# A change to a kernel

A Trainium2 kernel in raw Bass. Each change is traced through the code before it is run; then its result is given, and at the end why.

## The inputs

From the reference program:

~~~python
kernel_name = 'mk_flamingo_gated_d1_seqx_r4_7b5037'
~~~

The reference program's inputs, by name, type and shape:

~~~text
x: float32 [8, 512, 256]
ctx_1024: float32 [8, 512, 256]
g_xattn: float32 [1]
g_ffn: float32 [1]
L0_ffn_qweights: int32 [6, 256, 256]
L0_ffn_scales: float32 [6, 256, 16]
L0_ffn_biases: float32 [6, 256]
L0_ffn_lora_a: float32 [6, 32, 256]
L0_ffn_lora_b: float32 [6, 256, 32]
L0_ffn_ln_gamma: float32 [3, 256]
L0_ffn_ln_beta: float32 [3, 256]
~~~

## The kernel

This version passes the check below.

~~~python
from contextlib import ExitStack
import numpy as np
import concourse.bass as bass
from concourse import mybir
from concourse.alu_op_type import AluOpType as ALU
F32 = mybir.dt.float32
BF16 = mybir.dt.bfloat16
I32 = mybir.dt.int32
F32R = mybir.dt.float32r
ACT = mybir.ActivationFunctionType
B, S, D = 8, 512, 256
HEADS, HD = 16, 16
P = 128
T = S // P
NF = D // P
C = 64
NC = P // C
HH = HEADS // NF
SLOTS = 2
PAIRS = B // SLOTS
UNITS = SLOTS * T
PAIR_W = 2 * HD
BLOCKS = 3
LORA_ROWS = 3
LAYERS = 2 * BLOCKS
RANK = 32
GROUP = 16
QUERY_TILES = 4
BIAS_ROWS = 65
LN_EPS = 1e-5
LN_PASSES = BLOCKS + 1
C_ID, C_DIAG, C_PICK, C_CAUSAL, C_END = 0, P, 2 * P, 3 * P, 3 * P + C
def build(nc, x_d, ctx_d, gates_d, q_d, scale_d, bias_d, la_d, lbt_d, vec_d, const_d, tab_d, out_d):
    es = ExitStack()
    with es:
        def sb(name, shape, dt=F32):
            return es.enter_context(nc.sbuf_tensor(name, shape, dt))
        def before(name, shape):
            with nc.sbuf_tensor(name, shape, F32) as t:
                return t
        def sem(name):
            return es.enter_context(nc.semaphore(name))
        def per_slot(name):
            return [sem(f"{name}{s}") for s in range(SLOTS)]
        const = sb("const", [P, C_END])
        ident = const[:, C_ID:C_ID + P]
        diag16 = const[:, C_DIAG:C_DIAG + P]
        pick = const[:, C_PICK:C_PICK + P].rearrange("p (c n) -> p c n", c=NC)
        causal = const[:, C_CAUSAL:C_CAUSAL + C]
        tab = sb("tab", [P, T, 4, D])
        vec = sb("vec", [P, 3, BLOCKS, NF])
        gate = sb("gate", [P, 2])
        tanh_gate = sb("tanh_gate", [P, 2])
        minus_half = sb("minus_half", [P, T])
        w1 = sb("w1", [P, BLOCKS, NF, D])
        w2_hi = sb("w2_hi", [P, BLOCKS, NF, D], F32R)
        w2 = before("w2", [P, BLOCKS, NF, D])
        w2_lo = sb("w2_lo", [P, BLOCKS, NF, D], F32R)
        def weight(l):
            return w1[:, l // 2] if l % 2 == 0 else w2[:, l // 2]
        ones = sb("ones", [P, P], BF16)
        bias_rows = sb("bias_rows", [P, BLOCKS, D], BF16)
        x = sb("x", [P, SLOTS, T, D])
        ctx = sb("ctx", [P, SLOTS, T, D])
        v_chunk = sb("v_chunk", [P, SLOTS, T, HEADS, NC, HD])
        qr = sb("qr", [P, QUERY_TILES, D])
        kr = sb("kr", [P, SLOTS, T, D])
        q_prod = sb("q_prod", [P, 2, 2, D])
        k_prod = sb("k_prod", [P, 2, 2, D])
        qT = sb("qT", [P, SLOTS, NF, S])
        kT = sb("kT", [P, SLOTS, NF, S])
        q_wide = sb("q_wide", [P, SLOTS, NF, HH, S])
        u_exact = sb("u_exact", [P, NF, S])
        bias_h = u_exact[0:BIAS_ROWS].rearrange("p f n -> p (f n)")[:, 0:BLOCKS * D // 2].bitcast(BF16).rearrange(
            "p (b d) -> p b d", b=BLOCKS)
        intra = u_exact[:, 0].rearrange("p (b g n) -> p b g n", b=2, g=HEADS // 4)
        xstat = sb("xstat", [P, SLOTS, T, 6])
        xsum, minus_mean, xdiff = sb("xsum", [P, SLOTS, T]), sb("minus_mean", [P, SLOTS, T]), sb("xdiff", [P, SLOTS, T])
        xm2, xd2 = sb("xm2", [P, SLOTS, T]), sb("xd2", [P, SLOTS, T])
        xve = sb("xve", [P, SLOTS, T])
        row_gate = sb("row_gate", [P, SLOTS, T])
        xrs = sb("xrs", [P, SLOTS, T])
        st = sb("st", [P, SLOTS, 2, 2, 6])
        mv = sb("mv", [P, SLOTS, 2, 2, 2])
        ve = sb("ve", [P, SLOTS, 2, 2])
        nm = sb("nm", [P, SLOTS, 2, 2])
        nm2 = sb("nm2", [P, SLOTS, 2, 2])
        rs = sb("rs", [P, SLOTS, 2, 2])
        nb = sb("nb", [P, SLOTS, 2, 2])
        x1 = sb("x1", [P, SLOTS, T, D])
        zn = sb("zn", [P, SLOTS, T, D])
        shared = before("shared", [P, 4 * NF * S])
        state = shared[:, 0:2 * NF * S].rearrange("p (s r f n) -> p s r f n", s=SLOTS, r=4, f=NF)
        sT = shared[:, 2 * NF * S:3 * NF * S].rearrange("p (b h n) -> p b h n", b=2, h=HH)
        u_hi, u_lo = sb("u_hi", [P, NF, S], F32R), sb("u_lo", [P, NF, S], F32R)
        hT = [sb(f"h{s}", [P, NF, S]) for s in range(SLOTS - 1, -1, -1)][::-1]
        q_int = x1[:, :, :, :].rearrange("p s t d -> p (s t) d").bitcast(I32)
        q_int2 = zn[:, 0, :, :].bitcast(I32)
        bias_f = zn[0:BIAS_ROWS, 1, 0:BLOCKS, :]
        w_scale = shared[:, 0:NF * LAYERS * D].rearrange("p (k o) -> p k o", k=NF)
        la = shared[:, LAYERS * NF * D:(LAYERS * NF + 2) * D].rearrange("p (j o) -> p j o", j=2)
        lbt = shared[:, (LAYERS * NF + 2) * D:(LAYERS * NF + 4) * D].rearrange("p (j o) -> p j o", j=2)
        bank = [es.enter_context(nc.psum_tensor(f"bank{i}", [P, 512], F32)) for i in range(8)]
        const_in, vec_in, gate_in = sem("const_in"), sem("vec_in"), sem("gate_in")
        tab_in = [sem(f"tab_in{i}") for i in range(T // 2)]
        q_in, scale_in, lora_in, bias_in = sem("q_in"), sem("scale_in"), sem("lora_in"), sem("bias_in")
        x_in, ctx_in, wide_in = per_slot("x_in"), per_slot("ctx_in"), per_slot("wide_in")
        zn_moved = sem("zn_moved")
        v_zero, v_ready, wide_zero, ones_set, half_set = sem("v_zero"), sem("v_ready"), sem("wide_zero"), sem("ones_set"), sem("half_set")
        gate_tanh = sem("gate_tanh")
        bias_rounded, bias_rest, bias_set = sem("bias_rounded"), sem("bias_rest"), sem("bias_set")
        w_deq, w_scaled, lora_ps, w_ready = sem("w_deq"), sem("w_scaled"), sem("lora_ps"), sem("w_ready")
        x_stat, x_sum, x_mean, x_var = sem("x_stat"), sem("x_sum"), sem("x_mean"), sem("x_var")
        x_ve, x_rs, rg_ready = sem("x_ve"), sem("x_rs"), sem("rg_ready")
        q_mul, q_ready, k_mul, k_ready = sem("q_mul"), sem("q_ready"), sem("k_mul"), sem("k_ready")
        q_centred = sem("q_centred")
        t_ps, t_ev = sem("t_ps"), sem("t_ev")
        score_ps, score_ev = sem("score_ps"), sem("score_ev")
        state_ps, state_ev = sem("state_ps"), sem("state_ev")
        intra_ps, intra_ev = sem("intra_ps"), sem("intra_ev")
        tok_ps, x1_ready = sem("tok_ps"), sem("x1_ready")
        ln_st, ln_mv, ln_ve, ln_rs, ln_nb = sem("ln_st"), sem("ln_mv"), sem("ln_ve"), sem("ln_rs"), sem("ln_nb")
        zn_ready = sem("zn_ready")
        h_ps, h_ev_act, h_ev_dve = sem("h_ps"), sem("h_ev_act"), sem("h_ev_dve")
        y1_ps, z_ps, y2_ps, h_res = sem("y1_ps"), sem("z_ps"), sem("y2_ps"), sem("h_res")
        u_gelu = sem("u_gelu")
        u_lo_ready = [sem(f"u_lo_ready{f}") for f in range(NF)]
        w2_round, w2_rest = sem("w2_round"), sem("w2_rest")
        o_ps, o_ev = sem("o_ps"), sem("o_ev")
        x_v = x_d.rearrange("b (t p) d -> b p t d", p=P)
        ctx_v = ctx_d.rearrange("b (t p) d -> b p t d", p=P)
        out_v = out_d.rearrange("b (t p) d -> b p t d", p=P)
        def ln_event(k, s, d):
            return (k * SLOTS + s) * 2 + d
        LN_EVENTS = LN_PASSES * SLOTS * 2
        block = es.enter_context(nc.Block())
        @block.sync
        def _(sp):
            def load_x(p, s):
                sp.dma_start(x[:, s], x_v[SLOTS * p + s]).then_inc(x_in[s], 16)
            def load_ctx(p, s):
                sp.dma_start(ctx[:, s], ctx_v[SLOTS * p + s]).then_inc(ctx_in[s], 16)
            def load_tables(i):
                sp.dma_start(tab[:, 2 * i:2 * i + 2], tab_d[:, 2 * i:2 * i + 2]).then_inc(tab_in[i], 16)
            def spread_queries(p, s):
                sp.wait_ge(t_ev, 2 * UNITS * p + 2 * T * (s + 1))
                for h in range(HH):
                    rows = slice(h * HD, (h + 1) * HD)
                    sp.dma_start(q_wide[rows, s, :, h, :], qT[rows, s]).then_inc(wide_in[s], 16)
            def pair(p, more):
                if more:
                    for s in range(SLOTS):
                        sp.wait_ge(x1_ready, UNITS * p + T * (s + 1))
                        load_x(p + 1, s)
                        load_ctx(p + 1, s)
                    for s in range(SLOTS):
                        spread_queries(p + 1, s)
                for s in range(SLOTS):
                    sp.wait_ge(o_ev, 2 * SLOTS * p + 2 * (s + 1))
                    sp.dma_start(out_v[SLOTS * p + s], zn[:, s]).then_inc(zn_moved, 16)
            load_x(0, 0)
            load_tables(0)
            load_ctx(0, 0)
            load_tables(1)
            load_x(0, 1)
            load_ctx(0, 1)
            sp.dma_start(q_int, q_d[:, 0:8, :]).then_inc(q_in, 16)
            sp.dma_start(q_int2, q_d[:, 8:12, :]).then_inc(zn_moved, 16)
            groups = P // GROUP
            for k in range(NF):
                sp.dma_start(w_scale[:, k, :],
                             scale_d[k * groups:(k + 1) * groups].unsqueeze(1).broadcast_to([groups, GROUP, LAYERS * D])
                             ).then_inc(scale_in, 16)
            for s in range(SLOTS):
                sp.wait_ge(wide_zero, s + 1)
                spread_queries(0, s)
            with sp.Fori(0, PAIRS - 1) as p:
                pair(p, True)
            pair(PAIRS - 1, False)
            sp.wait_ge(zn_moved, 16 + 16 * SLOTS * PAIRS)
        @block.gpsimd
        def _(pool):
            def prepare_k(p, s, t):
                n = UNITS * p + T * s + t
                pool.wait_ge(ctx_in[s], 16 * p + 16)
                pool.tensor_tensor(k_prod[:, t % 2], ctx[:, s, t, :].unsqueeze(1).broadcast_to([P, 2, D]),
                                   tab[:, t, 2:4, :], ALU.mult).then_inc(k_mul, 1)
                pool.wait_ge(k_mul, n + 1)
                pairs = k_prod[:, t % 2].rearrange("p a (i r) -> p a i r", r=2)
                pool.tensor_tensor(kr[:, s, t, :].rearrange("p (i r) -> p i r", r=2), pairs[:, 0],
                                   pairs[:, 1, :, ::-1], ALU.add).then_inc(k_ready, 1)
            def prepare_q(p, s, t):
                n = UNITS * p + T * s + t
                u = T * s + t
                centred = qr[:, u % QUERY_TILES, :]
                pool.wait_ge(q_centred, n - UNITS + 1)
                pool.tensor_tensor(q_prod[:, t % 2], centred.unsqueeze(1).broadcast_to([P, 2, D]),
                                   tab[:, t, 0:2, :], ALU.mult).then_inc(q_mul, 1)
                pool.wait_ge(q_mul, n + 1)
                pairs = q_prod[:, t % 2].rearrange("p a (i r) -> p a i r", r=2)
                pool.tensor_tensor(centred.rearrange("p (i r) -> p i r", r=2), pairs[:, 0],
                                   pairs[:, 1, :, ::-1], ALU.add).then_inc(q_ready, 1)
            def gate_rows(p, s):
                pool.wait_ge(x_ve, SLOTS * p + s + 1)
                pool.tensor_tensor(xrs[:, s, :], xve[:, s, :], minus_half[:, :], ALU.pow).then_inc(x_rs, 1)
                pool.wait_ge(x_rs, SLOTS * p + s + 1)
                pool.tensor_tensor(row_gate[:, s, :], xrs[:, s, :], tanh_gate[:, 0:1].broadcast_to([P, T]),
                                   ALU.mult).then_inc(rg_ready, 1)
            def inverse_std(p, e):
                s, d = e // 2 % SLOTS, e % 2
                n = LN_EVENTS * p + e
                pool.wait_ge(ln_ve, 2 * n + 2)
                pool.tensor_tensor(rs[:, s, d], ve[:, s, d], minus_half[:, 0:2], ALU.pow).then_inc(ln_rs, 1)
                pool.wait_ge(ln_rs, n + 1)
                pool.tensor_tensor(nb[:, s, d], nm[:, s, d], rs[:, s, d], ALU.mult).then_inc(ln_nb, 1)
            def u_rest(p, blk, s):
                n = (BLOCKS * p + blk) * SLOTS + s
                pool.wait_ge(u_gelu, 2 * NF * n + 4)
                pool.tensor_tensor(u_lo[:, 1], u_exact[:, 1], u_hi[:, 1].bitcast(F32),
                                   ALU.subtract).then_inc(u_lo_ready[1], 1)
            def pair(p, more):
                for d in range(2):
                    inverse_std(p, ln_event(0, 0, d))
                for t in range(T - 1) if more else []:
                    prepare_k(p + 1, 0, t)
                for d in range(2):
                    inverse_std(p, ln_event(0, 1, d))
                    if more and d == 0:
                        prepare_k(p + 1, 0, T - 1)
                for blk in range(BLOCKS):
                    for s in range(SLOTS):
                        inverse_std(p, ln_event(blk + 1, s, 0))
                        if s == 1:
                            u_rest(p, blk, 0)
                        elif blk >= 1:
                            u_rest(p, blk - 1, 1)
                        inverse_std(p, ln_event(blk + 1, s, 1))
                        what, slot, t0 = ((prepare_q, 0, 0), (prepare_q, 0, 2), (prepare_k, 1, 0), (prepare_q, 1, 0),
                                          (prepare_k, 1, 2), (prepare_q, 1, 2))[SLOTS * blk + s]
                        for t in (t0, t0 + 1) if more else ():
                            what(p + 1, slot, t)
                for s in range(SLOTS) if more else []:
                    gate_rows(p + 1, s)
            pool.memset(minus_half[:, :], -0.5).then_inc(half_set, 1)
            pool.memset(ones[:, :], 1.0).then_inc(ones_set, 1)
            pool.memset(q_wide[:, 0].rearrange("p f h s -> p (f h s)"), 0.0).then_inc(wide_zero, 1)
            for s in range(SLOTS):
                for t in range(T):
                    pool.wait_ge(tab_in[t // 2], 16)
                    prepare_k(0, s, t)
                    if s == 1 and t % 2 == 1:
                        pool.wait_ge(bias_set, t // 2 + 2)
                        pool.tensor_tensor(bias_f, bias_f, bias_h[:, :, :], ALU.subtract).then_inc(bias_rest, 1)
            pool.wait_ge(half_set, 1)
            pool.wait_ge(gate_tanh, 1)
            for s in range(SLOTS):
                gate_rows(0, s)
            pool.memset(q_wide[:, 1].rearrange("p f h s -> p (f h s)"), 0.0).then_inc(wide_zero, 1)
            for b in range(BLOCKS):
                pool.wait_ge(w2_round, b + 1)
                pool.tensor_tensor(w2_lo[:, b], w2[:, b], w2_hi[:, b].bitcast(F32), ALU.subtract).then_inc(w2_rest, 1)
            with pool.Fori(0, PAIRS - 1) as p:
                pair(p, True)
            pair(PAIRS - 1, False)
        @block.scalar
        def _(act):
            act.dma_start(const[:, :], const_d).then_inc(const_in, 16)
            act.dma_start(bias_f, bias_d.partition_broadcast(BIAS_ROWS)).then_inc(bias_in, 16)
            act.dma_start(la[0:LORA_ROWS * RANK], la_d).then_inc(lora_in, 16)
            act.dma_start(lbt[0:LORA_ROWS * RANK], lbt_d).then_inc(lora_in, 16)
            act.dma_start(gate[:, :], gates_d.partition_broadcast(P)).then_inc(gate_in, 16)
            act.dma_start(vec[:, :, :, :], vec_d).then_inc(vec_in, 16)
            def normalise(p, e, src):
                s, d = e // 2 % SLOTS, e % 2
                act.wait_ge(ln_nb, LN_EVENTS * p + e + 1)
                for i in range(2):
                    act.activation(zn[:, s, 2 * d + i, :], src(s, d, i), ACT.Identity,
                                   bias=nb[:, s, d, i:i + 1], scale=rs[:, s, d, i:i + 1]).then_inc(zn_ready, 1)
            def from_x1(s, d, i):
                return x1[:, s, 2 * d + i, :]
            def from_y1(s, d, i):
                return bank[2 * s + d][:, i * D:(i + 1) * D]
            def evacuate_intra(p, u):
                act.wait_ge(intra_ps, 2 * UNITS * p + 2 * u + 2)
                if u >= 2:
                    act.wait_ge(tok_ps, UNITS * p + u - 1)
                act.activation(intra[:, u % 2].rearrange("p g n -> p (g n)"), bank[2 + u % 2][:, 0:256],
                               ACT.Copy).then_inc(intra_ev, 1)
            def spread_values(p, s, chunks=range(NC)):
                act.wait_ge(ctx_in[s], 16 * p + 16)
                for c in chunks:
                    rows = slice(c * C, (c + 1) * C)
                    act.activation(v_chunk[rows, s, :, :, c, :].rearrange("p t h e -> p (t h) e"),
                                   ctx[rows, s].rearrange("p t (h e) -> p (t h) e", e=HD),
                                   ACT.Copy).then_inc(v_ready, 1)
            def gelu(p, blk, s):
                n = (BLOCKS * p + blk) * SLOTS + s
                act.wait_ge(z_ps, n + 1)
                for dst in (u_hi, u_exact):
                    for f in range(NF):
                        act.activation(dst[:, f, :], bank[4 + 2 * s + f][:, :], ACT.Gelu,
                                       bias=vec[:, 1, blk, f:f + 1], scale=vec[:, 0, blk, f:f + 1]).then_inc(u_gelu, 1)
            def evacuate_qk(p, u, src):
                s, t = u // T, u % T
                act.wait_ge(t_ps, UNITS * p + u + 1)
                halves = src[:, :].rearrange("p (a n) -> p a n", a=4)
                cols = slice(t * P, (t + 1) * P)
                act.activation(qT[:, s, :, cols], halves[:, 0:NF], ACT.Copy).then_inc(t_ev, 1)
                act.activation(kT[:, s, :, cols], halves[:, NF:2 * NF], ACT.Copy).then_inc(t_ev, 1)
            def centre_queries(p, s, t):
                n = UNITS * p + T * s + t
                act.wait_ge(x_mean, UNITS // 2 * p + T // 2 * s + t // 2 + 1)
                act.wait_ge(t_ps, n + 2 - QUERY_TILES)
                for i in range(t, t + 2):
                    act.activation(qr[:, (T * s + i) % QUERY_TILES, :], x[:, s, i, :], ACT.Identity,
                                   bias=minus_mean[:, s, i:i + 1], scale=1.0).then_inc(q_centred, 1)
            def evacuate_h(p, s, f):
                act.wait_ge(h_ps, 3 * p + (f + 1 if s == 0 else 3))
                act.activation(hT[s][:, f, :], bank[6][:, :], ACT.Copy).then_inc(h_ev_act, 1)
            def pair(p, more):
                for u in range(UNITS):
                    evacuate_intra(p, u)
                    if u == T:
                        act.wait_ge(zn_moved, 16 + 16 * SLOTS * p)
                        for d in range(2):
                            normalise(p, ln_event(0, 0, d), from_x1)
                    if T < u < T + 1 + NF:
                        evacuate_h(p, 0, u - T - 1)
                normalise(p, ln_event(0, 1, 0), from_x1)
                if more:
                    centre_queries(p + 1, 0, 0)
                normalise(p, ln_event(0, 1, 1), from_x1)
                normalise(p, ln_event(1, 0, 0), from_y1)
                evacuate_h(p, 1, 0)
                normalise(p, ln_event(1, 0, 1), from_y1)
                for blk in range(BLOCKS):
                    for s in range(SLOTS):
                        e = SLOTS * blk + s
                        gelu(p, blk, s)
                        if blk + s < BLOCKS:
                            normalise(p, ln_event(blk + 1 + s, 1 - s, 0), from_y1)
                            if more and e in (0, 2, 3):
                                centre_queries(p + 1, *{0: (0, 2), 2: (1, 0), 3: (1, 2)}[e])
                            if more and e in (1, 4):
                                spread_values(p + 1, 0, range(e // 4, e // 4 + 1))
                            normalise(p, ln_event(blk + 1 + s, 1 - s, 1), from_y1)
                        if more and e in (1, 2):
                            for j in range(2):
                                evacuate_qk(p + 1, 2 * (e - 1) + j, bank[4 + 2 * s + j])
                for u in range(T, UNITS) if more else []:
                    evacuate_qk(p + 1, u, bank[u % 2])
                    if u == T + 1:
                        spread_values(p + 1, 1)
            act.wait_ge(const_in, 16)
            act.activation(v_chunk[:, :, :, :, :, :].rearrange("p s t h c e -> p (s t h c) e"),
                           const[:, 0:HD].unsqueeze(1).broadcast_to([P, SLOTS * T * HEADS * NC, HD]),
                           ACT.Copy, scale=0.0).then_inc(v_zero, 1)
            act.wait_ge(gate_in, 16)
            act.activation(tanh_gate[:, :], gate[:, :], ACT.Tanh).then_inc(gate_tanh, 1)
            act.wait_ge(v_zero, 1)
            spread_values(0, 0)
            def bias_part(j):
                act.activation(bias_h[:, :, :], bias_f, ACT.Copy).then_inc(bias_rounded, 1)
                act.wait_ge(bias_rounded, j + 1)
                act.activation(bias_rows[32 * j:32 * j + 1], bias_h[32 * j:32 * j + 1], ACT.Copy).then_inc(bias_set, 1)
            act.wait_ge(bias_in, 16)
            act.wait_ge(bias_set, 1)
            for u in range(UNITS):
                evacuate_qk(0, u, bank[6 + u % 2])
                if u in (1, 3, 7):
                    j = (u - 1) // 2 if u < 7 else 2
                    if j > 0:
                        act.wait_ge(bias_rest, j)
                    bias_part(j)
                if u == T - 1:
                    act.wait_ge(q_in, 16)
                    act.wait_ge(zn_moved, 16)
                    for l in range(LAYERS):
                        src = q_int[:, 2 * l:2 * l + 2, :] if l < 4 else q_int2[:, 2 * l - 8:2 * l - 6, :]
                        act.activation(weight(l), src, ACT.Copy, bias=-1.0, scale=1.0 / 7.5).then_inc(w_deq, 1)
                    spread_values(0, 1)
            act.wait_ge(w_ready, LAYERS)
            for b in range(BLOCKS):
                act.activation(w2_hi[:, b], w2[:, b], ACT.Copy).then_inc(w2_round, 1)
            act.wait_ge(vec_in, 16)
            with act.Fori(0, PAIRS - 1) as p:
                pair(p, True)
            pair(PAIRS - 1, False)
        @block.vector
        def _(dve):
            def x_statistics(p, s, t):
                n = UNITS * p + T * s + t
                m = UNITS // 2 * p + T // 2 * s + t // 2
                two = slice(t, t + 2)
                dve.wait_ge(x_in[s], 16 * p + 16)
                for i in range(t, t + 2):
                    dve.bn_stats(xstat[:, s, i, :], x[:, s, i, :]).then_inc(x_stat, 1)
                dve.wait_ge(x_stat, n + 2)
                dve.tensor_tensor(xsum[:, s, two], xstat[:, s, two, 1], xstat[:, s, two, 4],
                                  ALU.add).then_inc(x_sum, 1)
                dve.wait_ge(x_sum, m + 1)
                dve.tensor_scalar(minus_mean[:, s, two], xsum[:, s, two], -0.5, None, ALU.mult).then_inc(x_mean, 1)
                if t == T - 2:
                    b = SLOTS * p + s
                    dve.tensor_tensor(xdiff[:, s, :], xstat[:, s, :, 1], xstat[:, s, :, 4],
                                      ALU.subtract).then_inc(x_var, 1)
                    dve.scalar_tensor_tensor(xm2[:, s, :], xstat[:, s, :, 2], D * LN_EPS, xstat[:, s, :, 5],
                                             ALU.add, ALU.add).then_inc(x_var, 1)
                    dve.wait_ge(x_var, 3 * b + 2)
                    dve.scalar_tensor_tensor(xd2[:, s, :], xdiff[:, s, :], 0.25, xdiff[:, s, :],
                                             ALU.mult, ALU.mult).then_inc(x_var, 1)
                    dve.wait_ge(x_var, 3 * b + 3)
                    dve.scalar_tensor_tensor(xve[:, s, :], xm2[:, s, :], 1.0 / D, xd2[:, s, :],
                                             ALU.mult, ALU.add).then_inc(x_ve, 1)
            def prepare_first_q(s, t):
                dve.wait_ge(x_mean, T // 2 * s + t // 2 + 1)
                for i in range(t, t + 2):
                    dve.scalar_tensor_tensor(q_prod[:, i % 2], x[:, s, i, :].unsqueeze(1).broadcast_to([P, 2, D]),
                                             minus_mean[:, s, i:i + 1], tab[:, i, 0:2, :], ALU.add,
                                             ALU.mult).then_inc(q_mul, 1)
                for i in range(t, t + 2):
                    u = T * s + i
                    dve.wait_ge(q_mul, u + 1)
                    if u >= QUERY_TILES:
                        dve.wait_ge(t_ps, u - QUERY_TILES + 1)
                    pairs = q_prod[:, i % 2].rearrange("p a (i r) -> p a i r", r=2)
                    dve.tensor_tensor(qr[:, u % QUERY_TILES, :].rearrange("p (i r) -> p i r", r=2), pairs[:, 0],
                                      pairs[:, 1, :, ::-1], ALU.add).then_inc(q_ready, 1)
            def statistics(p, e, src, todo=range(2)):
                s, d = e // 2 % SLOTS, e % 2
                m = LN_EVENTS * p + e
                n = 2 * m
                for i in todo:
                    dve.bn_stats(st[:, s, d, i, :], src(s, d, i)).then_inc(ln_st, 1)
                if 1 not in todo:
                    return
                dve.wait_ge(ln_st, n + 2)
                dve.scalar_tensor_tensor(nm2[:, s, d], st[:, s, d, :, 1], -1.0, st[:, s, d, :, 4],
                                         ALU.mult, ALU.subtract).then_inc(ln_mv, 1)
                for i in range(2):
                    dve.bn_aggr(mv[:, s, d, i, :], st[:, s, d, i, :]).then_inc(ln_mv, 1)
                dve.wait_ge(ln_mv, 3 * m + 3)
                dve.tensor_scalar(ve[:, s, d], mv[:, s, d, :, 1], LN_EPS, None, ALU.add).then_inc(ln_ve, 1)
                dve.tensor_scalar(nm[:, s, d], nm2[:, s, d], 0.5, None, ALU.mult).then_inc(ln_ve, 1)
            def x1_statistics(p, u):
                dve.wait_ge(x1_ready, UNITS * p + u + 1)
                statistics(p, ln_event(0, u // T, u % T // 2), lambda s, d, i: x1[:, s, 2 * d + i, :],
                           range(u % 2, u % 2 + 1))
            def y1_statistics(p, blk, s, halves=range(2)):
                for d in halves:
                    dve.wait_ge(y1_ps, ((BLOCKS * p + blk) * SLOTS + s) * 2 + d + 1)
                    statistics(p, ln_event(blk + 1, s, d), lambda s, d, i: bank[2 * s + d][:, i * D:(i + 1) * D])
            def evacuate_scores(p, i):
                dve.wait_ge(score_ps, 2 * UNITS * p + i + 1)
                if i >= 2:
                    dve.wait_ge(intra_ps, 2 * UNITS * p + i - 1)
                dve.tensor_tensor(sT[:, i % 2], bank[i % 2][:, :].rearrange("p (h n) -> p h n", h=HH),
                                  causal.unsqueeze(1).broadcast_to([P, HH, C]), ALU.mult).then_inc(score_ev, 1)
            def evacuate_state(p, s, k):
                n = (NC * T - 1) * (SLOTS * p + s) + k
                dve.wait_ge(state_ps, n + 1)
                u_read = T * s + (k - 3) // NC
                if k >= 3:
                    dve.wait_ge(tok_ps, UNITS * p + u_read + 1)
                quarters = [P, NF, P // PAIR_W, PAIR_W]
                dve.tensor_tensor(
                    state[:, s, (k + 1) % 4].rearrange("p f (j n) -> p f j n", n=PAIR_W),
                    bank[6 + s][:, 0:NF * PAIR_W].rearrange("p (f n) -> p f n", f=NF).unsqueeze(2).broadcast_to(quarters),
                    diag16.rearrange("p (j n) -> p j n", n=PAIR_W).unsqueeze(1).broadcast_to(quarters),
                    ALU.mult).then_inc(state_ev, 1)
            def residual_x1(p, u):
                s, t = u // T, u % T
                dve.wait_ge(tok_ps, UNITS * p + u + 1)
                dve.scalar_tensor_tensor(x1[:, s, t, :], bank[4 + u % 2][:, 0:256], row_gate[:, s, t:t + 1],
                                         x[:, s, t, :], ALU.mult, ALU.add).then_inc(x1_ready, 1)
            def evacuate_h(p):
                dve.wait_ge(h_ps, 3 * p + 3)
                dve.tensor_copy(hT[1][:, 1, :], bank[7][:, :]).then_inc(h_ev_dve, 1)
            def u_rest(p, blk, s, f=0):
                n = (BLOCKS * p + blk) * SLOTS + s
                dve.wait_ge(u_gelu, 2 * NF * n + NF + f + 1)
                dve.tensor_tensor(u_lo[:, f], u_exact[:, f], u_hi[:, f].bitcast(F32),
                                  ALU.subtract).then_inc(u_lo_ready[f], 1)
            def residual_h(p, blk, s):
                n = (BLOCKS * p + blk) * SLOTS + s
                for f in range(NF):
                    dve.wait_ge(y2_ps, NF * n + f + 1)
                    dve.scalar_tensor_tensor(hT[s][:, f, :], bank[2 * s + f][:, :], vec[:, 2, blk, f:f + 1],
                                             hT[s][:, f, :], ALU.add, ALU.add).then_inc(h_res, 1)
            def output(p, s):
                for d in range(2):
                    dve.wait_ge(o_ps, (SLOTS * p + s) * 2 + d + 1)
                    dve.scalar_tensor_tensor(zn[:, s, 2 * d:2 * d + 2, :].rearrange("p t d -> p (t d)"),
                                             bank[4 + 2 * s + d][:, :], tanh_gate[:, 1:2],
                                             x1[:, s, 2 * d:2 * d + 2, :].rearrange("p t d -> p (t d)"),
                                             ALU.mult, ALU.add).then_inc(o_ev, 1)
            def pair(p, more):
                dve.wait_ge(rg_ready, SLOTS * (p + 1))
                for i in range(2 * UNITS):
                    u, f = i // 2, i % 2
                    evacuate_scores(p, i)
                    if i >= 1 and (i - 1) % (NC * T) < NC * T - 1:
                        evacuate_state(p, (i - 1) // (NC * T), (i - 1) % (NC * T))
                    if f == 1 and u >= 1:
                        residual_x1(p, u - 1)
                        x1_statistics(p, u - 1)
                if more:
                    x_statistics(p + 1, 0, 0)
                residual_x1(p, UNITS - 1)
                x1_statistics(p, UNITS - 1)
                y1_statistics(p, 0, 0)
                evacuate_h(p)
                if more:
                    x_statistics(p + 1, 0, 2)
                for blk in range(BLOCKS):
                    for s in range(SLOTS):
                        if blk + s < BLOCKS:
                            y1_statistics(p, blk + s, 1 - s, range(0, 1))
                            u_rest(p, blk, s)
                            y1_statistics(p, blk + s, 1 - s, range(1, 2))
                        else:
                            for f in range(NF):
                                u_rest(p, blk, s, f)
                            output(p, 0)
                        residual_h(p, blk, s)
                        if more and (blk, s) in ((0, 0), (0, 1)):
                            x_statistics(p + 1, 1, 2 * s)
                output(p, 1)
            dve.memset(bias_rows[:, :, :].rearrange("p b d -> p (b d)"), 0.0).then_inc(bias_set, 1)
            for s in range(SLOTS):
                for t in range(0, T, 2):
                    dve.wait_ge(tab_in[t // 2], 16)
                    x_statistics(0, s, t)
                    prepare_first_q(s, t)
            dve.wait_ge(scale_in, 16 * NF)
            for l in range(LAYERS):
                dve.wait_ge(w_deq, l + 1)
                dve.tensor_tensor(weight(l), weight(l), w_scale[:, :, l * D:(l + 1) * D], ALU.mult).then_inc(w_scaled, 1)
            for l in range(LAYERS):
                dve.wait_ge(w_scaled, l + 1)
                dve.wait_ge(lora_ps, l + 1)
                dve.tensor_tensor(weight(l).rearrange("p k o -> p (k o)"), bank[l][:, :],
                                  weight(l).rearrange("p k o -> p (k o)"), ALU.add).then_inc(w_ready, 1)
            dve.wait_ge(gate_tanh, 1)
            dve.wait_ge(const_in, 16)
            dve.wait_ge(vec_in, 16)
            with dve.Fori(0, PAIRS - 1) as p:
                pair(p, True)
            pair(PAIRS - 1, False)
        @block.tensor
        def _(pe):
            def transpose_qk(p, u, dst):
                s, t = u // T, u % T
                pe.wait_ge(q_ready, UNITS * p + u + 1)
                pe.wait_ge(k_ready, UNITS * p + u + 1)
                for a, src in enumerate((qr[:, u % QUERY_TILES], kr[:, s, t])):
                    for f in range(NF):
                        col = (a * NF + f) * P
                        last = pe.transpose(dst[:, col:col + P], src[:, f * P:(f + 1) * P], ident)
                last.then_inc(t_ps, 1)
            def scores(p, i):
                u, f = i // 2, i % 2
                s, t = u // T, u % T
                if u % T == 0 and f == 0:
                    pe.wait_ge(wide_in[s], 16 * HH * (p + 1))
                    pe.wait_ge(t_ev, 2 * UNITS * (p + 1))
                    pe.wait_ge(v_ready, NC * (SLOTS * p + s + 1))
                    pe.wait_ge(ctx_in[s], 16 * (p + 1))
                if i >= 2:
                    pe.wait_ge(score_ev, 2 * UNITS * p + i - 1)
                for c in range(NC):
                    cols = slice(t * P + c * C, t * P + (c + 1) * C)
                    last = pe.matmul(bank[i % 2][c * C:(c + 1) * C, :], kT[:, s, f, cols], q_wide[:, s, f, :, cols],
                                     start=True, stop=True)
                last.then_inc(score_ps, 1)
            def update_state(p, s, k):
                t, c = k // NC, k % NC
                n = (NC * T - 1) * (SLOTS * p + s) + k
                if k >= 1:
                    pe.wait_ge(state_ev, n)
                elif s == 0:
                    pe.wait_ge(t_ev, 2 * UNITS * (p + 1))
                for f in range(NF):
                    for j in range(P // PAIR_W):
                        heads = slice(HH * f + 2 * j, HH * f + 2 * j + 2)
                        cols = slice(PAIR_W * j, PAIR_W * (j + 1))
                        last = pe.matmul(bank[6 + s][cols, f * PAIR_W:(f + 1) * PAIR_W],
                                         kr[:, s, t, f * P + PAIR_W * j:f * P + PAIR_W * (j + 1)],
                                         v_chunk[:, s, t, heads, c, :],
                                         start=(k == 0 and f == 0), stop=(k == NC * T - 2), skip_group_check=True)
                last.then_inc(state_ps, 1)
            def intra_chunk(p, i):
                u, f = i // 2, i % 2
                s, t = u // T, u % T
                pe.wait_ge(score_ev, 2 * UNITS * p + i + 1)
                if f == 0 and u >= 2:
                    pe.wait_ge(intra_ev, UNITS * p + u - 1)
                for h in range(HH):
                    head = HH * f + h
                    j, g = head % 4, head // 4
                    last = pe.matmul(bank[2 + u % 2][32 * j:32 * (j + 1), g * C:(g + 1) * C],
                                     v_chunk[:, s, t, head].rearrange("p c e -> p (c e)"), sT[:, i % 2, h, :],
                                     start=True, stop=True)
                last.then_inc(intra_ps, 1)
            def to_tokens(p, u):
                s, t = u // T, u % T
                pe.wait_ge(intra_ev, UNITS * p + u + 1)
                if u >= 2:
                    pe.wait_ge(x1_ready, UNITS * p + u - 1)
                k = min(NC * t, NC * T - 2)
                pe.wait_ge(state_ev, (NC * T - 1) * (SLOTS * p + s) + k + 1)
                out = bank[4 + u % 2]
                for c in range(NC):
                    chunk = NC * t + c
                    rows = slice(c * C, (c + 1) * C)
                    first = True
                    if chunk > 0:
                        for f in range(NF):
                            pe.matmul(out[rows, f * P:(f + 1) * P], qT[:, s, f, chunk * C:(chunk + 1) * C],
                                      state[:, s, chunk % 4, f, :], start=first, stop=False, skip_group_check=True)
                            first = False
                    for g in range(HEADS // 4):
                        last = pe.matmul(out[rows, g * C:(g + 1) * C], intra[:, u % 2, g, :], pick[:, c, :],
                                         start=first, stop=True, skip_group_check=True)
                        first = False
                last.then_inc(tok_ps, 1)
            def transpose_half(dst, s, f):
                for t in range(T):
                    last = pe.transpose(dst[:, t * P:(t + 1) * P], zn[:, s, t, f * P:(f + 1) * P], ident)
                return last
            def h_to_features(p):
                pe.wait_ge(zn_ready, 2 * LN_EVENTS * p + 2 * ln_event(0, 1, 1) + 2)
                pe.wait_ge(h_ev_act, 3 * p + NF)
                for f in range(NF):
                    last = transpose_half(bank[6 + f], 1, f)
                last.then_inc(h_ps, 1)
            def h_half_to_features(p, f):
                if f == 0:
                    pe.wait_ge(zn_ready, 2 * LN_EVENTS * p + 2 * ln_event(0, 0, 1) + 2)
                else:
                    pe.wait_ge(h_ev_act, 3 * p + f)
                transpose_half(bank[6], 0, f).then_inc(h_ps, 1)
            def linear1_head(p, blk, s, t):
                n = (BLOCKS * p + blk) * SLOTS + s
                if t == 0 and blk == 0:
                    pe.wait_ge(h_ev_act, 3 * p + NF + s)
                    if s == 1:
                        pe.wait_ge(h_ev_dve, p + 1)
                elif blk > 0 and t % 2 == 0:
                    pe.wait_ge(h_res, NF * (n - SLOTS) + 1 + t // 2)
                out = bank[2 * s + t // 2][:, (t % 2) * D:(t % 2 + 1) * D]
                pe.matmul(out, ones[:, :], bias_rows[:, blk, :], start=(t % 2 == 0), stop=False, skip_group_check=True)
                pe.matmul(out, hT[s][:, 0, t * P:(t + 1) * P], w1[:, blk, 0, :], start=False, stop=False,
                          skip_group_check=True)
            def linear1_tail(p, blk, s, t):
                n = (BLOCKS * p + blk) * SLOTS + s
                if blk > 0 and t == 0:
                    pe.wait_ge(h_res, NF * (n - SLOTS) + 2)
                out = bank[2 * s + t // 2][:, (t % 2) * D:(t % 2 + 1) * D]
                last = pe.matmul(out, hT[s][:, 1, t * P:(t + 1) * P], w1[:, blk, 1, :], start=False, stop=True,
                                 skip_group_check=True)
                if t % 2 == 1:
                    last.then_inc(y1_ps, 1)
            def linear1(p, blk, s, tiles=range(T)):
                for t in tiles:
                    linear1_head(p, blk, s, t)
                    linear1_tail(p, blk, s, t)
            def z_to_features(p, blk, s, d, more):
                pe.wait_ge(zn_ready, 2 * LN_EVENTS * p + 2 * ln_event(blk + 1, s, d) + 2)
                e = SLOTS * blk + s
                if more and d == 0 and e in (3, 4):
                    pe.wait_ge(t_ev, 2 * UNITS * (p + 1) + 4 * (e - 3) + 4)
                for f in range(NF):
                    for t in range(2 * d, 2 * d + 2):
                        last = pe.transpose(bank[4 + 2 * s + f][:, t * P:(t + 1) * P],
                                            zn[:, s, t, f * P:(f + 1) * P], ident)
                if d == 1:
                    last.then_inc(z_ps, 1)
            def linear2(p, blk, s):
                n = (BLOCKS * p + blk) * SLOTS + s
                if blk == 0 and s == 0:
                    pe.wait_ge(w2_rest, BLOCKS)
                pe.wait_ge(u_gelu, 2 * NF * n + NF)
                for f in range(NF):
                    for i, (w, k) in enumerate((w, k) for k in range(NF) for w in (w2_hi, w2_lo)):
                        pe.matmul(bank[2 * s + f][:, :], w[:, blk, k, f * P:(f + 1) * P], u_hi[:, k, :],
                                  start=(i == 0), stop=False)
                for f in range(NF):
                    for k in range(NF):
                        if f == 0:
                            pe.wait_ge(u_lo_ready[k], n + 1)
                        last = pe.matmul(bank[2 * s + f][:, :], w2_hi[:, blk, k, f * P:(f + 1) * P], u_lo[:, k, :],
                                         start=False, stop=(k == NF - 1))
                    last.then_inc(y2_ps, 1)
            def h_to_tokens(p, s):
                n = (BLOCKS * p + BLOCKS - 1) * SLOTS + s
                for f in range(NF):
                    pe.wait_ge(h_res, NF * n + f + 1)
                    for t in range(T):
                        col = (t % 2) * D + f * P
                        last = pe.transpose(bank[4 + 2 * s + t // 2][:, col:col + P],
                                            hT[s][:, f, t * P:(t + 1) * P], ident)
                        if f == NF - 1 and t % 2 == 1:
                            last.then_inc(o_ps, 1)
            def transpose_next(p, s, free, turn):
                for j in range(2):
                    u = T * s + 2 * turn + j
                    if s == 1 and turn == 1:
                        pe.wait_ge(t_ev, 2 * UNITS * (p + 1) + 2 * (u - 2) + 2)
                    transpose_qk(p + 1, u, bank[free + j])
            def pair(p, more):
                for i in range(2 * UNITS):
                    u, f = i // 2, i % 2
                    scores(p, i)
                    if i >= 1:
                        intra_chunk(p, i - 1)
                        if (i - 1) % (NC * T) < NC * T - 1:
                            update_state(p, (i - 1) // (NC * T), (i - 1) % (NC * T))
                    if f == 0 and T + 2 <= u < T + 2 + NF:
                        h_half_to_features(p, u - T - 2)
                    if f == 1 and u >= 1:
                        to_tokens(p, u - 1)
                intra_chunk(p, 2 * UNITS - 1)
                to_tokens(p, UNITS - 1)
                linear1(p, 0, 0)
                h_to_features(p)
                for blk in range(BLOCKS):
                    for s in range(SLOTS):
                        other = blk + s < BLOCKS
                        z_to_features(p, blk, s, 0, more)
                        for t in range(2) if other else []:
                            linear1_head(p, blk + s, 1 - s, t)
                        z_to_features(p, blk, s, 1, more)
                        if other:
                            for t in range(2):
                                linear1_tail(p, blk + s, 1 - s, t)
                            linear1(p, blk + s, 1 - s, range(2, T))
                        else:
                            h_to_tokens(p, 0)
                            if more:
                                transpose_next(p, 1, 0, 0)
                        linear2(p, blk, s)
                        e = SLOTS * blk + s
                        if more and e in (1, 2):
                            transpose_next(p, 0, 4 + 2 * s, e - 1)
                if more:
                    transpose_next(p, 1, 0, 1)
                h_to_tokens(p, 1)
            def lora_product(l):
                rows = slice(RANK * (l % LORA_ROWS), RANK * (l % LORA_ROWS + 1))
                for k in range(NF):
                    last = pe.matmul(bank[l][:, k * D:(k + 1) * D], la[rows, l // LORA_ROWS, k * P:(k + 1) * P],
                                     lbt[rows, l // LORA_ROWS, :], start=True, stop=True)
                last.then_inc(lora_ps, 1)
            pe.wait_ge(const_in, 16)
            pe.wait_ge(lora_in, 32)
            for u in range(UNITS):
                if u >= 2:
                    pe.wait_ge(t_ev, 2 * u - 2)
                transpose_qk(0, u, bank[6 + u % 2])
                if u == 1 or u == 3:
                    for l in range(LAYERS // 2 * (u // 2), LAYERS // 2 * (u // 2 + 1)):
                        lora_product(l)
            pe.wait_ge(w_ready, LAYERS)
            pe.wait_ge(bias_set, 4)
            pe.wait_ge(ones_set, 1)
            with pe.Fori(0, PAIRS - 1) as p:
                pair(p, True)
            pair(PAIRS - 1, False)
def constants():
    f = np.float32
    lin = np.linspace(np.log(1.0 / 32.0), np.log(1.0 / 512.0), HEADS).astype(f)
    gamma = (f(1.0) - np.exp(lin)).astype(f).astype(np.float64)
    pos = np.arange(S, dtype=f)
    base = ((np.arange(0, HD, 2, dtype=f) + f(0.4 * HD)) / f(1.4 * HD)).astype(np.float64)
    scale = base[None, :] ** (pos.astype(np.float64) / 512.0)[:, None]
    inv_freq = (1.0 / 10000.0 ** (np.arange(HD // 2, dtype=f) / f(HD // 2))).astype(f)
    angle = (pos[:, None] * inv_freq[None, :]).astype(f).astype(np.float64)
    decay = gamma[None, :] ** (pos.astype(np.float64) - S // 2)[:, None]
    def table(trig, sign, scl, dec):
        return dec[:, :, None, None] * (trig * scl)[:, None, :, None] * np.array(sign)[None, None, None, :]
    tabs = [table(np.cos(angle), [1, 1], scale, decay), table(np.sin(angle), [1, -1], scale, decay),
            table(np.cos(angle), [1, 1], 1 / scale, 1 / decay), table(np.sin(angle), [1, -1], 1 / scale, 1 / decay)]
    tab = np.stack([a.reshape(T, P, D) for a in tabs], axis=2).transpose(1, 0, 2, 3)
    i = np.arange(P)
    const = np.zeros((P, C_END), f)
    const[:, C_ID:C_ID + P] = np.eye(P)
    const[:, C_DIAG:C_DIAG + P] = i[:, None] // HD == i[None, :] // HD
    for c in range(NC):
        for j in range(4):
            for e in range(HD):
                const[32 * j + HD * c + e, C_PICK + c * C + HD * j + e] = 1
    const[:, C_CAUSAL:C_CAUSAL + C] = np.arange(C)[None, :] >= i[:, None] % C
    return const, np.ascontiguousarray(tab.astype(f))
def kernel(x, ctx_1024, g_xattn, g_ffn, L0_ffn_qweights, L0_ffn_scales, L0_ffn_biases, L0_ffn_lora_a, L0_ffn_lora_b,
           L0_ffn_ln_gamma, L0_ffn_ln_beta):
    import concourse.bacc as bacc
    from concourse.bass_utils import run_bass_kernel_spmd
    def c(a):
        return np.ascontiguousarray(a)
    def rows_below(a):
        return c(a.reshape(-1, LORA_ROWS, RANK, D).transpose(1, 2, 0, 3).reshape(LORA_ROWS * RANK, -1, D))
    const, tab = constants()
    q, biases = np.asarray(L0_ffn_qweights), np.asarray(L0_ffn_biases)
    vec = np.stack([np.asarray(L0_ffn_ln_gamma), np.asarray(L0_ffn_ln_beta), biases[1::2]])
    arrays = {
        "x": c(x), "ctx": c(ctx_1024),
        "gates": c(np.concatenate([np.asarray(g_xattn), np.asarray(g_ffn)])),
        "qweights": c(q.transpose(2, 0, 1).reshape(NF, P, LAYERS, D).transpose(1, 2, 0, 3).reshape(P, LAYERS * NF, D)),
        "scales": c(np.asarray(L0_ffn_scales).transpose(2, 0, 1).reshape(D // GROUP, LAYERS * D)),
        "bias1": c(biases[0::2]),
        "lora_a": rows_below(np.asarray(L0_ffn_lora_a)),
        "lora_bt": rows_below(np.asarray(L0_ffn_lora_b).transpose(0, 2, 1)),
        "vectors": c(vec.reshape(3, BLOCKS, NF, P).transpose(3, 0, 1, 2)),
        "const": const, "tables": tab,
    }
    nc = bacc.Bacc("TRN2", target_bir_lowering=False, num_devices=1)
    args = [nc.dram_tensor(f"in_{k}", a.shape, mybir.dt.from_np(a.dtype), kind="ExternalInput").ap()
            for k, a in arrays.items()]
    out = nc.dram_tensor("out", (B, S, D), F32, kind="ExternalOutput").ap()
    build(nc, *args, out)
    r = run_bass_kernel_spmd(nc, [{f"in_{k}": a for k, a in arrays.items()}], core_ids=[0])
    return r.results[0]["out"]
~~~

## The check

Each version is built for the chip and then run in the instruction-level simulator with its race detector on. The run must end, and the outputs must be finite and agree with the reference within bounds. A version can fail by a data race, a semaphore race, a deadlock, NaN or inf, wrong values, a read of memory that it has not written, or a refusal by the build. The simulator fills memory that was never written with NaN and refuses most reads of bytes that still belong to an earlier tile.

## Change 1, to the kernel above

~~~diff
--- before.py
+++ after.py
@@ -103,7 +103,8 @@
         bank = [es.enter_context(nc.psum_tensor(f"bank{i}", [P, 512], F32)) for i in range(8)]
         const_in, vec_in, gate_in = sem("const_in"), sem("vec_in"), sem("gate_in")
         tab_in = [sem(f"tab_in{i}") for i in range(T // 2)]
-        q_in, scale_in, lora_in, bias_in = sem("q_in"), sem("scale_in"), sem("lora_in"), sem("bias_in")
+        q_in, lora_in, bias_in = sem("q_in"), sem("lora_in"), sem("bias_in")
+        scale_in = [sem(f"scale_in{k}") for k in range(NF)]
         x_in, ctx_in, wide_in = per_slot("x_in"), per_slot("ctx_in"), per_slot("wide_in")
         zn_moved = sem("zn_moved")
         v_zero, v_ready, wide_zero, ones_set, half_set = sem("v_zero"), sem("v_ready"), sem("wide_zero"), sem("ones_set"), sem("half_set")
@@ -170,7 +171,7 @@
             for k in range(NF):
                 sp.dma_start(w_scale[:, k, :],
                              scale_d[k * groups:(k + 1) * groups].unsqueeze(1).broadcast_to([groups, GROUP, LAYERS * D])
-                             ).then_inc(scale_in, 16)
+                             ).then_inc(scale_in[k], 16)
             for s in range(SLOTS):
                 sp.wait_ge(wide_zero, s + 1)
                 spread_queries(0, s)
@@ -241,6 +242,9 @@
                             what(p + 1, slot, t)
                 for s in range(SLOTS) if more else []:
                     gate_rows(p + 1, s)
+            def bias_less_row(j):
+                pool.wait_ge(bias_set, j + 2)
+                pool.tensor_tensor(bias_f, bias_f, bias_h[:, :, :], ALU.subtract).then_inc(bias_rest, 1)
             pool.memset(minus_half[:, :], -0.5).then_inc(half_set, 1)
             pool.memset(ones[:, :], 1.0).then_inc(ones_set, 1)
             pool.memset(q_wide[:, 0].rearrange("p f h s -> p (f h s)"), 0.0).then_inc(wide_zero, 1)
@@ -248,13 +252,13 @@
                 for t in range(T):
                     pool.wait_ge(tab_in[t // 2], 16)
                     prepare_k(0, s, t)
-                    if s == 1 and t % 2 == 1:
-                        pool.wait_ge(bias_set, t // 2 + 2)
-                        pool.tensor_tensor(bias_f, bias_f, bias_h[:, :, :], ALU.subtract).then_inc(bias_rest, 1)
+                if s == 0:
+                    bias_less_row(0)
             pool.wait_ge(half_set, 1)
             pool.wait_ge(gate_tanh, 1)
             for s in range(SLOTS):
                 gate_rows(0, s)
+            bias_less_row(1)
             pool.memset(q_wide[:, 1].rearrange("p f h s -> p (f h s)"), 0.0).then_inc(wide_zero, 1)
             for b in range(BLOCKS):
                 pool.wait_ge(w2_round, b + 1)
@@ -367,18 +371,20 @@
             act.wait_ge(bias_set, 1)
             for u in range(UNITS):
                 evacuate_qk(0, u, bank[6 + u % 2])
-                if u in (1, 3, 7):
-                    j = (u - 1) // 2 if u < 7 else 2
-                    if j > 0:
-                        act.wait_ge(bias_rest, j)
-                    bias_part(j)
+                if u == 1:
+                    bias_part(0)
                 if u == T - 1:
                     act.wait_ge(q_in, 16)
                     act.wait_ge(zn_moved, 16)
                     for l in range(LAYERS):
                         src = q_int[:, 2 * l:2 * l + 2, :] if l < 4 else q_int2[:, 2 * l - 8:2 * l - 6, :]
                         act.activation(weight(l), src, ACT.Copy, bias=-1.0, scale=1.0 / 7.5).then_inc(w_deq, 1)
-                    spread_values(0, 1)
+                if u == T + 1:
+                    act.wait_ge(bias_rest, 1)
+                    bias_part(1)
+            spread_values(0, 1)
+            act.wait_ge(bias_rest, 2)
+            bias_part(2)
             act.wait_ge(w_ready, LAYERS)
             for b in range(BLOCKS):
                 act.activation(w2_hi[:, b], w2[:, b], ACT.Copy).then_inc(w2_round, 1)
@@ -532,12 +538,14 @@
                     dve.wait_ge(tab_in[t // 2], 16)
                     x_statistics(0, s, t)
                     prepare_first_q(s, t)
-            dve.wait_ge(scale_in, 16 * NF)
+            for k in range(NF):
+                dve.wait_ge(scale_in[k], 16)
+                for l in range(LAYERS):
+                    dve.wait_ge(w_deq, l + 1)
+                    dve.tensor_tensor(weight(l)[:, k], weight(l)[:, k], w_scale[:, k, l * D:(l + 1) * D],
+                                      ALU.mult).then_inc(w_scaled, 1)
             for l in range(LAYERS):
-                dve.wait_ge(w_deq, l + 1)
-                dve.tensor_tensor(weight(l), weight(l), w_scale[:, :, l * D:(l + 1) * D], ALU.mult).then_inc(w_scaled, 1)
-            for l in range(LAYERS):
-                dve.wait_ge(w_scaled, l + 1)
+                dve.wait_ge(w_scaled, LAYERS + l + 1)
                 dve.wait_ge(lora_ps, l + 1)
                 dve.tensor_tensor(weight(l).rearrange("p k o -> p (k o)"), bank[l][:, :],
                                   weight(l).rearrange("p k o -> p (k o)"), ALU.add).then_inc(w_ready, 1)
@@ -648,6 +656,9 @@
                         pe.wait_ge(h_ev_dve, p + 1)
                 elif blk > 0 and t % 2 == 0:
                     pe.wait_ge(h_res, NF * (n - SLOTS) + 1 + t // 2)
+                if blk == 0 and s == 0 and t == 0:
+                    pe.wait_ge(bias_set, 4)
+                    pe.wait_ge(ones_set, 1)
                 out = bank[2 * s + t // 2][:, (t % 2) * D:(t % 2 + 1) * D]
                 pe.matmul(out, ones[:, :], bias_rows[:, blk, :], start=(t % 2 == 0), stop=False, skip_group_check=True)
                 pe.matmul(out, hT[s][:, 0, t * P:(t + 1) * P], w1[:, blk, 0, :], start=False, stop=False,
@@ -762,8 +773,6 @@
                     for l in range(LAYERS // 2 * (u // 2), LAYERS // 2 * (u // 2 + 1)):
                         lora_product(l)
             pe.wait_ge(w_ready, LAYERS)
-            pe.wait_ge(bias_set, 4)
-            pe.wait_ge(ones_set, 1)
             with pe.Fori(0, PAIRS - 1) as p:
                 pair(p, True)
             pair(PAIRS - 1, False)
~~~

### Trace

1. The hunks, in order.
- H1: `scale_in` becomes a list of NF = 2 semaphores.
- H2: each `w_scale[:, k, :]` DMA increments `scale_in[k]` by 16.
- H3: new Pool helper `bias_less_row(j)`: waits `bias_set >= j + 2`, computes `bias_f -= bias_h`, increments `bias_rest`.
- H4: the calls move. j = 0 comes after slot 0's `prepare_k`, j = 1 after `gate_rows` and before the memset of `q_wide[:, 1]`.
- H5: on ACT, `bias_part(0)` at u = 1, `bias_part(1)` at u = 5, `spread_values(0, 1)` and `bias_part(2)` after the loop.
- H6: the DVE scaling is split by k into 12 increments of `w_scaled`; the LoRA add waits for `LAYERS + l + 1`.
- H7 and H8: the PE waits `bias_set >= 4` and `ones_set >= 1` move from the prologue into `linear1_head` at blk = 0, s = 0, t = 0.

2. Scale DMAs. Each DMA has its own semaphore and DVE waits for the full 16 on it. The Trainium skill, DMA: Bandwidth & Descriptors, states that only the full count means that all data landed. One semaphore more stays in range.

3. H6 counts. k = 0 gives `w_scaled` 1..6 and k = 1 gives 7..12. Layer l is complete at 7 + l = `LAYERS + l + 1`: 7 for l = 0, 12 for l = 5. Both operands are [128, 256] fp32 in SBUF from partition 0. Every multiply is behind `w_deq >= l + 1`. This closes.

4. The bias chain. `bias_set` becomes 1 at the DVE memset. `bias_part(0)` makes it 2, Pool j = 0 makes `bias_rest` 1, `bias_part(1)` makes 3, Pool j = 1 makes `bias_rest` 2, `bias_part(2)` makes 4. Each Pool subtract waits for the previous row copy, which itself followed `bias_rounded`. Each rewrite of `bias_h` waits for `bias_rest`, so Pool's read and ACT's own earlier row copy are finished. The chain is strictly serial and each wait has one way to be met.

5. Is there a cycle?
- Pool j = 0 needs ACT at u = 1. That needs `t_ps >= 2`, hence `k_ready >= 2` (already issued by Pool) and `q_ready >= 2`. DVE's first `t_ps` wait comes at u = 4.
- ACT at u = 5 needs `t_ps >= 6` and `bias_rest >= 1`. Pool gives the latter before `k_ready` 5..8.
- Pool j = 1 needs `bias_set >= 3` from ACT at u = 5. Before it, `gate_rows` needs `x_ve >= 2`, which DVE gives in `x_statistics(0, 1, 2)` after `t_ps >= 2`.
- ACT after the loop needs `bias_rest >= 2`, and only then `w_ready >= 6`. DVE needs `w_deq` (ACT at u = 3) and `lora_ps` (PE at u = 1, 3).
- `wide_zero` reaches 2 after j = 1; SP's wait on it feeds only the pair loop.

No wait depends on a later instruction of its own engine.

6. `spread_values(0, 1)` moves later. `v_ready` still counts 2 for slot 0, then 4. `scores` waits `v_ready >= NC * (s + 1)` at i = 0 and i = 8. `update_state` for s = 1 first runs at i = 9, behind that wait. The readers remain ordered.

7. What did the removed prologue wait `pe.wait_ge(bias_set, 4)` also order? It placed all of PE's pair work after the whole bias chain. The buffers aliased with the bias tensors are therefore checked.
- `bias_f = zn[0:65, 1, 0:3, :]`. ACT reads it last in the first activation of `bias_part(2)`, then waits `bias_rounded >= 3`. The next writer is ACT's `normalise` for s = 1. Pool's last access finished before `bias_rest >= 2`. Closed.
- `bias_h` is the first 768 / 2 = 384 fp32 columns of `u_exact`, partitions 0..64. `intra = u_exact[:, 0]` is [P, 2, 4, 64]: `intra[:, 0]` holds columns 0..255 and `intra[:, 1]` columns 256..511. Both overlap `bias_h`.

8. The last read of `bias_h` is `act.activation(bias_rows[64:65], bias_h[64:65], ACT.Copy).then_inc(bias_set, 1)`, raising `bias_set` to 4. The next write of those bytes is `evacuate_intra(0, 0)` on ACT, into `intra[:, 0]`, all 128 partitions, partition 64 included. Which waits lie between?
- ACT: `w_ready >= 6`, three `w2_hi` copies, `vec_in >= 16`, `intra_ps >= 2`.
- Before the change, `intra_ps` came from PE matmuls behind `bias_set >= 4`, so the write followed the completion of the read.
- After the change, PE reaches `intra_ps` 2 through `w_ready`, `wide_in[0]`, `t_ev >= 16`, `v_ready >= 2`, `ctx_in[0]` and `score_ev`. `t_ev` 16 is ACT's u = 7 copy, which precedes `bias_part(2)`. `score_ev` comes from DVE, behind `rg_ready >= 2`, `score_ps` and `gate_tanh`. `rg_ready` precedes Pool j = 1. `w_ready` rests on `w_deq`, from u = 3.
- `w2_round` is consumed by Pool only, and `w2_rest` by `linear2`, far later.

No semaphore path leads from `bias_set` 4 to this write. What remains is ACT's queue order.

9. Does queue order cover a read followed by a write on ScalarE? The Trainium skill, PSUM — Partial Sum Buffer, states that the ScalarE queue is strict FIFO; that is issue order. For a write after a read on one engine, the Trainium skill does not say that completion is ordered. Three `w2_hi` activations stand between the two instructions. In the kernel's own code this class of pair is ordered through semaphores: `q_prod` reuse on Pool sits behind `q_mul` and alternating slots, yet `prepare_k` at t = 2 overwrites `k_prod[:, 0]`, read by the t = 0 add. There the wait `k_mul >= 2` at t = 1 covers the t = 1 multiply, issued after that add, so completion in queue order carries it. Here ACT waits on no increment of its own issued after the row copy: `bias_rounded >= 3` precedes it, and `w2_round` is never waited on by ACT. The pair has no completion edge at all.

10. A counter-check against the passing code. DVE `prepare_first_q(0, 2)` overwrites `q_prod[:, 0]`, read by the add at u = 0; between them DVE waits `x_stat >= 4`, a later increment of its own. `normalise` rewrites `nb` readers only through other engines. `statistics` overwrites `st` after `ln_mv` waits. These pairs are all covered, so the passing code gives no case of an uncovered same-engine write after read, and the suspicion of step 8 stays open.

11. `bias_rows` and `ones`. Their only readers are in `linear1_head`, whose first call is `linear1(p, 0, 0)` at t = 0, where the new waits stand. On later trips the constants 4 and 1 are already met. PE's other early work is still behind `w_ready >= 6`, which frees banks 0..5 and `w_scale`, aliased with `state` and `sT`. `la` and `lbt` were read before `lora_ps`.

12. Weighing. Counts, shapes and the wait graph hold, so no deadlock or wrong count is forecast. One ordering was lost: ACT's read of `bias_h[64:65]` in `bias_part(2)` against ACT's write of `intra[:, 0]` in the first `evacuate_intra`, formerly ordered by PE's prologue wait on `bias_set >= 4`. Only queue order remains, on every schedule. The forecast is a data race at the first `evacuate_intra`; a pass follows only if queue order on ScalarE counts as ordering for a write after a read.

Verdict before the run: it fails with a data race (chance of passing: 45 in 100).

### Result

The version failed with a data race.

~~~text
RaceCondition: Single-core race (core 0)
WRITE(u_exact) without proper synchronization with prior op READ(u_exact) which is Activation instruction #40, but this WRITE is only synchronized with Activation instructions through #39.
Prior Instruction I-700 : ACT Activation wait:S[bias_rounded]>=3 out=[dt.bfloat16@bias_rows_set+49152:[[768, 1], [1, 768]]] in=[dt.bfloat16@u_exact_set+131072:[[2048, 1], [1, 768]], 0, 1, 0] func=ActivationFunctionType.Copy  update:S[bias_set]++1
Current Instruction I-716 : ACT Activation wait:S[intra_ps]>=R[Activation_tmp_713] out=[dt.float32@u_exact_set:[[1024, 128], [1, 256]]] in=[dt.float32@bank2_set:[[512, 128], [1, 256]], 0, 1, 0] func=ActivationFunctionType.Copy  update:S[intra_ev]++1
~~~

## Trying a fix

Step 8 found this fault: Activation #40, I-700, is the row copy in `bias_part(2)` reading `bias_h` in `u_exact`. I-716 is `evacuate_intra`, synchronized only through #39. ACT must wait for I-700's own increment, `bias_set` 4, keeping the moved PE waits.

~~~diff
--- before.py
+++ after.py
@@ -390,4 +390,5 @@
                 act.activation(w2_hi[:, b], w2[:, b], ACT.Copy).then_inc(w2_round, 1)
             act.wait_ge(vec_in, 16)
+            act.wait_ge(bias_set, 4)
             with act.Fori(0, PAIRS - 1) as p:
                 pair(p, True)
~~~

The count 4 needs the DVE memset and all three row copies, so no `u_exact` write in the pair code precedes the last `bias_h` read. All four increments are issued before the wait and need nothing after it, so no deadlock arises. `bias_f` is covered by `bias_rounded >= 3`, `w_scale` by `w_scaled >= 12`. The remaining risk is another ordering that the removed PE waits gave and this first message hid. Chance of passing: 91 in 100.

The patched version passed the check.

The run confirms that the added `act.wait_ge(bias_set, 4)` restores the lost ordering; it was not run on a chip. The patch cures the fault: the first `intra` write now follows the completion of the last `bias_h` read. It keeps every hunk of the change and gives up only ACT's freedom to enter the pair loop before that row copy completes. The three `w2_hi` copies are still issued ahead of the wait.

## Why change 1 failed

The message shows it on ScalarE: the detector asks for a semaphore path or an explicit drain for a write after a read even on one engine. Before the change, the PE prologue's `pe.wait_ge(bias_set, 4)` preceded every increment of `intra_ps`, so the wait in `evacuate_intra` carried that path.

Harm on a chip is not settled: the Trainium skill, PSUM — Partial Sum Buffer, calls the ScalarE queue strict FIFO, and three `w2_hi` copies lie between.

The trace in hindsight. Steps 7 and 8 decided it: they asked what the moved PE wait also ordered and looked for a path through every wait in between.

Step 10 is false in "`normalise` rewrites `nb` readers": `normalise` reads `nb`; Pool's `inverse_std` writes it.

The result settles the doubt of steps 9 and 12 for the check: the detector does not count ScalarE queue order for a write after a read. In the patched version the check found no other fault.

To carry over. When a wait is moved later, list every buffer whose accesses it ordered, aliases included. Check that each later write of those bytes still has a semaphore path from the earlier reads and writes, and each later read one from the earlier writes, also when both run on the same engine, where an explicit drain between them serves too; two matmuls on PE are apart from this, unless they write from different row tiles of one tiling mode into one PSUM bank and quadrant.
